# Gaussian-filter edge convolutions followed by graph convolutions over pairs of graphs

A Trainium2 kernel in Tile, and a series of changes to it. Each change is traced through the code, then its result is given.

`sparse_stack` ranks and compacts the edges of each graph into slots, stores them in DRAM scratch tiles, and then walks two layers of graph pairs. For each pair it loads `d`, `j` and `w`, forms Gaussians on the scalar engine, runs the filter matmuls through `ps_x` and `ps_w`, gathers node features through `ps_g`, and multiplies and sums messages on the vector engine. Node updates and the later graph convolutions are Python generators, stepped between the edge stages and sharing the two buffers of tag `"n"` in `ps_n`. Tile's dependency tracking orders conflicting reads and writes, and pool slots are reused tag by tag. A flag from the sparse path decides whether `dense_stack` recomputes everything.

## The inputs

The reference program's inputs, by name, type and shape:

~~~text
x: float32 [128, 64, 128]
adj: float32 [128, 64, 64]
L0_gnn_widths: float32 [20]
L0_gnn_offsets: float32 [20]
L0_gnn_w_in2f: float32 [128, 128]
L0_gnn_fw1: float32 [20, 128]
L0_gnn_fb1: float32 [128]
L0_gnn_fw2: float32 [128, 128]
L0_gnn_fb2: float32 [128]
L0_gnn_ow1: float32 [128, 128]
L0_gnn_ob1: float32 [128]
L0_gnn_ow2: float32 [128, 128]
L0_gnn_ob2: float32 [128]
L1_gnn_W1: float32 [128, 64]
L1_gnn_b1: float32 [128]
L1_gnn_W2: float32 [128, 128]
L1_gnn_b2: float32 [128]
L1_gnn_Wa: float32 [128, 128]
L1_gnn_Wd1: float32 [128, 128]
L1_gnn_bd1: float32 [128]
L1_gnn_Wd2: float32 [128, 128]
L1_gnn_bd2: float32 [128]
L2_gnn_W0: float32 [128, 128]
L2_gnn_b0: float32 [128]
L2_gnn_W1: float32 [128, 128]
L2_gnn_b1: float32 [128]
L2_gnn_W2: float32 [128, 128]
L2_gnn_b2: float32 [128]
L3_gnn_W: float32 [128, 128]
L3_gnn_b: float32 [128]
~~~

## The kernel

This version passes the check below. Parts that the changes do not touch are left out, as marked.

~~~python
from collections import deque
from itertools import chain
from contextlib import ExitStack, nullcontext
import numpy as np
import concourse.bass as bass
import concourse.tile as tile
from concourse import mybir
from concourse.masks import make_identity
from concourse._compat import with_exitstack
F32 = mybir.dt.float32
AF = mybir.ActivationFunctionType
ALU = mybir.AluOpType
AX = mybir.AxisListType
PSUM = bass.MemoryType.PSUM
DRAM = bass.MemoryType.DRAM
P = 128
A = 64
EDGES = A * A
C = 128
CUTOFF = 5.0
NG0 = 20
NG1 = 64
LN_EPS = 1e-5
GCN_EPS = 1e-6
MAGIC = 1.5 * 2.0**23
PI = float(np.pi)
TINY = float(np.finfo(np.float32).tiny)
# ... lines 28 to 31 left out
CAPS = (
# ... lines 33 to 45 left out
LOW = ((22, 22, 22, 21, 21, 22, 21, 20), (25, 25, 25, 25, 24, 24, 24, 23))
EVEN = tuple(tuple(sum(c) for c in caps) for caps in CAPS)
ODD = tuple(
    tuple(sum(c) - c[0] + low for c, low in zip(caps, lows)) for caps, lows in zip(CAPS, LOW)
)
BASES = tuple(
    tuple((sum(c[1:]),) + tuple(sum(c[1:r]) for r in range(1, 8)) for c in caps) for caps in CAPS
)
GSLOTS = tuple(tuple(4 * (a + b) for a, b in zip(*both)) for both in zip(EVEN, ODD))
CHUNKS = tuple(tuple(n // 3 for n in sizes) for sizes in GSLOTS)
MAX_SLOTS, MAX_CHUNK = max(map(max, GSLOTS)), max(map(max, CHUNKS))
ROUNDS = (5, 4, 4, 4, 4, 3, 3, 3)
FAR = -1e30
X_LIMIT = 40.0
def offsets1():
    spacing = np.float32(CUTOFF) / np.float32(NG1 - 1)
    return np.append(np.arange(NG1 - 1, dtype=np.float32) * spacing, np.float32(CUTOFF))
@with_exitstack
def dense_stack(ctx: ExitStack, tc: tile.TileContext, t: dict, out: bass.AP):
    nc = tc.nc
    x, adj = t["x"], t["adj"]
    NB = x.shape[0]
    NP = NB // 2
    GS = 4
    const = ctx.enter_context(tc.tile_pool(name="const", bufs=1))
    dram = ctx.enter_context(tc.tile_pool(name="scratch", bufs=1, space=DRAM))
    edge = ctx.enter_context(tc.tile_pool(name="edge", bufs=3))
    work = ctx.enter_context(tc.tile_pool(name="work", bufs=2))
    node = ctx.enter_context(tc.tile_pool(name="node", bufs=2))
    ps_x = ctx.enter_context(tc.tile_pool(name="ps_x", bufs=2, space=PSUM))
    ps_w = ctx.enter_context(tc.tile_pool(name="ps_w", bufs=2, space=PSUM))
    ps_n = ctx.enter_context(tc.tile_pool(name="ps_n", bufs=2, space=PSUM))
    def dram_ap(ap, offset, dims):
        return bass.AP(tensor=ap.tensor, offset=ap.offset + offset, ap=dims)
    def load_matrix(name, rows=C, queue=nc.scalar):
        w = const.tile([rows, C], F32, name=f"w_{name}")
        queue.dma_start(w, t[name])
        return w
    def load_column(name, queue=nc.scalar):
        b = const.tile([P, 1], F32, name=f"c_{name}")
        queue.dma_start(b, t[name].rearrange("(p o) -> p o", o=1))
        return b
    def load_row(name, times=1, queue=nc.scalar):
        b = const.tile([1, times * C], F32, name=f"r_{name}")
        queue.dma_start(b, dram_ap(t[name], 0, [[0, 1], [0, times], [1, C]]))
        return b
    def loads(n):
# ... lines 93 to 95 left out
        d = edge.tile([P, span], F32, tag="d", name=f"d_{n}")
# ... lines 97 to 101 left out
        w = edge.tile([P, EDGES], F32, tag="w", name=f"w_{n}")
        nc.sync.dma_start(w, dram_ap(weight_dram[layer], b * EDGES, [[0, P], [1, EDGES]]))
        return d, w
    ident = const.tile([P, P], F32, name="ident")
    make_identity(nc, ident)
    ones = const.tile([1, P], F32, name="ones")
    nc.vector.memset(ones, 1.0)
    neg_half = const.tile([P, NP], F32, name="neg_half")
    nc.gpsimd.memset(neg_half, -0.5)
    half_pi = const.tile([P, 1], F32, name="half_pi")
    nc.vector.memset(half_pi, PI / 2)
    x_all = const.tile([P, NP, C], F32, name="x_all")
# ... lines 114 to 116 left out
    rc_dram = dram.tile([NB, EDGES], F32, name="rc_dram")
    a2_dram = dram.tile([NB, EDGES], F32, name="a2_dram")
# ... lines 119 to 121 left out
    for q in range(4):
        cut = slice(q * 1024, (q + 1) * 1024)
        dd = work.tile([NB, 1024], F32, tag="a", name=f"rc_d{q}", bufs=3)
        nc.sync.dma_start(dd, adj_rows[:, cut])
        r = work.tile([NB, 1024], F32, tag="h", name=f"rc_r{q}")
# ... lines 127 to 132 left out
        rc = work.tile([NB, 1024], F32, tag="p", name=f"rc_{q}")
# ... lines 134 to 140 left out
    def act(*args, **kw):
        nonlocal n_act
        n_act += 1
        with tc.issue_after(table.ins) if n_act <= 400 else nullcontext():
            return nc.scalar.activation(*args, **kw)
    neg_off = [const.tile([P, 1], F32, name=f"neg_off{i}") for i in range(2)]
    coeff0 = const.tile([P, 1], F32, name="coeff0")
    width0 = const.tile([P, 1], F32, name="width0")
    fw1 = const.tile([P, 4, C], F32, name="fw1")
# ... lines 150 to 165 left out
    w1t = const.tile([P, 2, C], F32, name="w1t")
    nc.gpsimd.memset(w1t, 0.0)
    def filter_layer(layer):
# ... lines 169 to 194 left out
        p["nb1"] = const.tile([P, 1], F32, name=f"nb1_{layer}")
        nc.vector.tensor_scalar(p["nb1"], p["b1"], -1.0, None, ALU.mult)
        u = ps_n.tile([P, 512], F32, tag="n", name=f"shift_{layer}")
        nc.tensor.matmul(u[:, 0:1], lhsT=p["w2"], rhs=p["b1"], start=True, stop=True)
        p["b2s"] = const.tile([P, 1], F32, name=f"b2s_{layer}")
# ... lines 200 to 205 left out
    def late_constants():
# ... lines 207 to 214 left out
        a_all = g["a"] = const.tile([P, NP, A], F32, name="a_all")
# ... lines 216 to 219 left out
        eye = const.tile([P, A], F32, name="eye")
        nc.vector.tensor_add(eye, ident[:, 0:A], ident[:, A : 2 * A])
        deg = const.tile([P, NP], F32, name="deg")
# ... lines 223 to 227 left out
        g["dinv2"] = const.tile([P, NP], F32, name="dinv2")
        g["dinv3"] = const.tile([P, NP], F32, name="dinv3")
        some = const.tile([P, NP], F32, name="some")
# ... lines 231 to 237 left out
        for i in (2, 3):
            g[f"blk{i}"] = const.tile([P, GS, P], F32, name=f"blk{i}")
            nc.gpsimd.memset(g[f"blk{i}"], 0.0)
            yield
    def layernorm(y, dst, n, name):
        stats = node.tile([P, n, 6], F32, tag=f"st{n}", name=f"st_{name}")
        mv = node.tile([P, n, 2], F32, tag=f"mv{n}", name=f"mv_{name}")
# ... lines 245 to 248 left out
        rstd = node.tile([P, n], F32, tag=f"rs{n}", name=f"rs_{name}")
# ... lines 250 to 259 left out
    def node_before(layer, p):
        w = layers[layer]
        tp = ps_n.tile([P, 512], F32, tag="n", name=f"xT_{layer}_{p}")
        nc.tensor.transpose(tp[:, 0:P], x_all[:, p, :], ident)
        xt = node.tile([P, P], F32, tag="xt", name=f"xt_{layer}_{p}")
        nc.vector.tensor_copy(xt, tp[:, 0:P])
        yield
        yp = ps_n.tile([P, 512], F32, tag="n", name=f"yT_{layer}_{p}")
        nc.tensor.matmul(yp[:, 0:P], lhsT=w["win"], rhs=xt, start=True, stop=True)
        y = node.tile([P, P], F32, tag="y", name=f"y_{layer}_{p}", bufs=3)
# ... lines 270 to 272 left out
    def node_after(layer, p, agg):
        w = layers[layer]
        u = ps_n.tile([P, 512], F32, tag="n", name=f"u_{layer}_{p}")
# ... lines 276 to 278 left out
        a = node.tile([P, P], F32, tag="na", name=f"na_{layer}_{p}")
        act(a, u[:, 0:P], AF.Abs, bias=w["c1"])
        h = node.tile([P, P], F32, tag="nh", name=f"nh_{layer}_{p}")
# ... lines 282 to 289 left out
        o = ps_n.tile([P, 512], F32, tag="n", name=f"o_{layer}_{p}")
        nc.tensor.matmul(o[:, 0:P], lhsT=ones, rhs=w["c2"], start=True, stop=False)
        nc.tensor.matmul(o[:, 0:P], lhsT=h, rhs=w["o2"], start=False, stop=True)
        y = node.tile([P, 1, C], F32, tag="ny", name=f"ny_{layer}_{p}")
# ... lines 294 to 296 left out
    def elu(ps, bias, name, twice=False):
        m = node.tile([P, 512], F32, tag="em", name=f"em_{name}")
        r = node.tile([P, 512], F32, tag="er", name=f"er_{name}")
# ... lines 300 to 310 left out
    def graph_convs(k):
        pairs = slice(k * GS, (k + 1) * GS)
        xs = x_all[:, pairs, :]
        def bank(name):
            ps = ps_n.tile([P, 512], F32, tag="n", name=f"{name}_{k}")
            return ps, ps.rearrange("p (s c) -> p s c", s=GS)
        def normal(i):
# ... lines 318 to 328 left out
            nT = node.tile([P, GS, P], F32, tag=f"nT{i}", name=f"nT{i}_{k}")
# ... lines 330 to 332 left out
        def times(name, lhs, rhs):
            flat, ps = bank(name)
            for s in range(GS):
                nc.tensor.matmul(ps[:, s, :], lhsT=lhs(s), rhs=rhs(s), start=True, stop=True)
            y = node.tile([P, GS, P], F32, tag="gy", name=f"gy_{name}_{k}")
            nc.vector.tensor_copy(y, ps)
            return y
        def biased(name, bias, lhs, rhs):
            flat, ps = bank(name)
            nc.tensor.matmul(flat, lhsT=ones, rhs=bias, start=True, stop=False)
            for s in range(GS):
                nc.tensor.matmul(ps[:, s, :], lhsT=lhs(s), rhs=rhs(s), start=False, stop=s == GS - 1)
            return ps
# ... lines 346 to 349 left out
        xt = node.tile([P, 512], F32, tag="gxt", name=f"gxt_{k}")
# ... lines 351 to 364 left out
        z = node.tile([P, GS, C], F32, tag="gz", name=f"gz2_{k}")
# ... lines 366 to 372 left out
        z = node.tile([P, GS, C], F32, tag="gz", name=f"gz3_{k}")
# ... lines 374 to 379 left out
    half = const.tile([P, 1], F32, name="half")
    nc.vector.memset(half, 0.5)
    neg_one = const.tile([P, 1], F32, name="neg_one")
    nc.vector.memset(neg_one, -1.0)
    def gaussians(n, d):
        w = layers[n // NB]
        act(d, d, AF.Square, bias=w["off"])
        act(d, d, AF.Exp, scale=w["coeff"])
# ... lines 388 to 398 left out
    def weigh(n, k, y, weights):
        v = weights[:, k * 1024 : (k + 1) * 1024].rearrange("f (i j) -> f i j", j=A)
        o = (n % 2) * A
        nc.gpsimd.tensor_tensor(
            v, v, y[:, o : o + A].unsqueeze(1).to_broadcast([P, 16, A]), ALU.mult
        )
    def filter_in(c):
        w = c["w"]
        ps = ps_x.tile([P, 2, 512], F32, tag="x", name=f"px_{c['id']}")
# ... lines 408 to 412 left out
        a = work.tile([P, 2, 512], F32, tag="a", name=f"a_{c['id']}", bufs=3)
# ... lines 414 to 417 left out
    def hidden(c):
        c["h"] = work.tile([P, 2, 512], F32, tag="h", name=f"h_{c['id']}")
        nc.vector.scalar_tensor_tensor(c["h"], c["ps"], c["w"]["nb1"], c["a"], ALU.max, ALU.add)
    def filter_out(c):
        c["pw"] = []
        for j in range(2):
            pw = ps_w.tile([P, 512], F32, tag="w", name=f"pw_{c['id']}_{j}")
            nc.tensor.matmul(pw, lhsT=c["w"]["w2"], rhs=c["h"][:, j, :], start=True, stop=True)
            c["pw"].append(pw)
    def message(c):
        m = work.tile([P, 2, 512], F32, tag="p", name=f"m_{c['id']}")
        for j in range(2):
            nc.vector.scalar_tensor_tensor(
                m[:, j, :], c["pw"][j], c["w"]["b2s"], c["wv"][:, j, :], ALU.add, ALU.mult
            )
        c["m"] = m
    def collect(c):
        nc.vector.tensor_reduce(
            c["av"], c["m"].rearrange("f q (i j) -> f q i j", j=A), AX.X, ALU.add
        )
        if c["done"] is not None:
            background.append(c["done"])
    urgent, background = deque(), deque([late_constants()])
    def run(queue, n):
        while queue and n:
            try:
                next(queue[0])
                n -= 1
            except StopIteration:
                queue.popleft()
    N = 2 * NB
# ... lines 449 to 453 left out
    def then(layer, p, agg):
        yield from node_after(layer, p, agg)
        if layer == 1 and p % GS == GS - 1:
            background.append(graph_convs(p // GS))
# ... lines 458 to 470 left out
    for n in range(N):
# ... lines 472 to 476 left out
        if b % 2 == 0:
            agg = node.tile([P, 2, A], F32, tag="agg", name=f"agg_{layer}_{p}")
# ... lines 479 to 498 left out
def sparse_stack(ctx: ExitStack, tc: tile.TileContext, t: dict, out: bass.AP, flag):
    nc = tc.nc
    x, adj = t["x"], t["adj"]
    NB = x.shape[0]
    NP = NB // 2
    GS = 4
    PACE = 4
    GROUPS = [[slice(GS * q, GS * (q + 1)) for q in range(NP // GS)]]
    GROUPS.append(GROUPS[0][2:] + [slice(0, 4), slice(4, 6), slice(6, 7), slice(7, 8)])
    NS = NP // 8
    const = ctx.enter_context(tc.tile_pool(name="sconst", bufs=1))
    dram = ctx.enter_context(tc.tile_pool(name="sscratch", bufs=1, space=DRAM))
    edge = ctx.enter_context(tc.tile_pool(name="sedge", bufs=2))
    ps_n = ctx.enter_context(tc.tile_pool(name="sps_n", bufs=2, space=PSUM))
    def pair_at(n):
        return n // NP, (n + 8 * (n // NP)) % NP
    def in_order(first, last, engines):
        block = nc.cur_bb.bb.instructions
        start, stop = (
            next(k for k in reversed(range(len(block))) if block[k] is ins) + 1
            for ins in (first, last)
        )
        last_of = {}
        names = {e.engine for e in engines}
        for ins in block[start:stop]:
            if ins.engine not in names:
                continue
            if ins.engine in last_of:
                tc.add_manual_dep(
                    ins, last_of[ins.engine],
                    mybir.DependencyInfo(
                        mybir.DependencyClass.NoSync, mybir.DependencyReason.DATA
                    ),
                    reason="in_order",
                )
            last_of[ins.engine] = ins.name
    ident = const.tile([P, P], F32, name="ident")
    make_identity(nc, ident)
    ones = const.tile([3, P], BF16, name="ones")
    nc.vector.memset(ones, 1.0)
    neg_half = const.tile([P, NP], F32, name="neg_half")
    nc.gpsimd.memset(neg_half, -0.5)
    half_pi = const.tile([P, 1], F32, name="half_pi")
    nc.vector.memset(half_pi, PI / 2)
    half = const.tile([P, 1], F32, name="half")
    nc.vector.memset(half, 0.5)
    one = const.tile([P, 1], F32, name="one")
    nc.vector.memset(one, 1.0)
    ln_eps = const.tile([P, 1], F32, name="ln_eps")
    nc.vector.memset(ln_eps, LN_EPS)
    neg_one = const.tile([P, 1], F32, name="neg_one")
    nc.vector.memset(neg_one, -1.0)
    row_i = const.tile([P, 5], I32, name="row_i")
# ... lines 552 to 558 left out
    columns = const.tile([P, P], F32, name="columns")
    column_i = const.tile([P, P], I32, name="column_i")
    nc.gpsimd.iota(column_i, pattern=[[1, P]], base=0, channel_multiplier=0)
    nc.vector.tensor_copy(columns, column_i)
    row = const.tile([P, 5], F32, name="row")
    nc.vector.tensor_copy(row, row_i)
    near = row[:, 3:4]
    a_all = const.tile([P, NP, A + 1], F32, name="a_all")
    adj_sorted = dram.tile([NB, A, A], F32, name="adj_sorted")
    x_sorted = [dram.tile([NB, n * C], F32, name=f"x_sorted{k}") for k, n in enumerate((48, 16))]
    x_all = const.tile([P, NP, C], F32, name="x_all")
# ... lines 570 to 575 left out
    )
    x_parts = list(zip(parts, (slice(0, 48 * C), slice(48 * C, A * C))))
    spare = x_all[:, NP - 8 :, :].rearrange("i p c -> i (p c)")
    all_ones, row_wide, place_on = (spare[:, k * P : (k + 1) * P] for k in range(3))
    nc.gpsimd.memset(all_ones, 1.0)
    nc.vector.tensor_scalar(row_wide, columns, 0.0, row[:, 0:1], ALU.mult, ALU.add)
    key_of = const.tile([P, 2], F32, name="key_of")
    nc.vector.tensor_scalar(key_of[:, 0:1], row[:, 0:1], 15.5, float(P), ALU.is_gt, ALU.mult)
    nc.vector.tensor_scalar(key_of[:, 1:2], row[:, 0:1], 15.5, 2.0**21, ALU.is_lt, ALU.mult)
    nc.vector.tensor_sub(key_of[:, 1:2], key_of[:, 1:2], row[:, 0:1])
    first = nc.cur_bb.bb.instructions[-1]
    def dram_ap(ap, offset, dims):
        return bass.AP(tensor=ap.tensor, offset=ap.offset + offset, ap=dims)
    def load_matrix(name, rows=C):
        w = const.tile([rows, C], F32, name=f"w_{name}")
        nc.scalar.dma_start(w, t[name])
        return w
    def column(name):
        return t[name].rearrange("(p o) -> p o", o=1)
    def load_column(name):
        b = const.tile([P, 1], F32, name=f"c_{name}")
        nc.scalar.dma_start(b, column(name))
        return b
    def load_terms(name):
        b = const.tile([1, C], F32, name=f"r_{name}")
        nc.scalar.dma_start(b, t[name].rearrange("(o p) -> o p", o=1))
        yield
        part_ = const.tile([1, 3, C], BF16, name=f"p_{name}")
        for i in range(3):
            nc.vector.tensor_copy(part_[:, i, :], b)
            if i < 2:
                nc.vector.tensor_sub(b, b, part_[:, i, :])
            yield
        terms = const.tile([3, GS, C], BF16, name=f"t_{name}")
        for s in range(GS):
            nc.sync.dma_start(terms[:, s, :], part_[0:1].rearrange("o i c -> o (i c)"))
        g["b3"] = terms
    def load_rows(name):
        b = const.tile([P, C], F32, name=f"b_{name}")
        nc.scalar.dma_start(b, dram_ap(t[name], 0, [[0, P], [1, C]]))
        return b
    neg_off = [const.tile([P, 1], F32, name=f"neg_off{i}") for i in range(2)]
    coeff0 = const.tile([P, 1], F32, name="coeff0")
    width0 = const.tile([P, 1], F32, name="width0")
    fw1 = const.tile([P, 3, C], F32, name="fw1")
# ... lines 621 to 623 left out
    for b in range(2):
        for k in range(3):
            at = slice(A * b + NG0 * k, A * b + NG0 * (k + 1))
            nc.scalar.dma_start(fw1[at, k, :], t["L0_gnn_fw1"])
        at = slice(A * b, A * b + 3 * NG0)
        for to, name in ((width0, "L0_gnn_widths"), (neg_off[0], "L0_gnn_offsets")):
            nc.scalar.dma_start(to[at, :], dram_ap(t[name], 0, [[0, 3], [1, NG0], [1, 1]]))
    given = spare[:, 3 * P : 3 * P + 3 * A].rearrange("g (k i) -> g k i", k=3)
    table = const.tile([NB, 2, A], F32, name="table")
    places = [given[:, 2, :], const.tile([NB, A], F32, name="place1")]
    rows_on = const.tile([NB, A], F32, name="rows_on")
    odd = const.tile([P, 5], F32, name="odd")
    nc.gpsimd.memset(odd, 0.0)
    found = const.tile([P, 2, NS], F32, name="found")
    def run(queue, n):
        held = None
        while queue and n:
            try:
                held = next(queue[0])
                n -= 1
            except StopIteration:
                queue.popleft()
        return held
    def wait_steps(n):
        yield from (None for _ in range(n))
    def count(v, pool, total):
        w = pool.tile([NB, A, A - 2], BF16, tag="m", name="halves")
        n, first = A, 0
        while n > 2:
            n //= 2
            to = w[:, :, first : first + n]
            nc.vector.tensor_add(to, v[:, :, 0:n], v[:, :, n : 2 * n])
            v, first = to, first + n
            yield from wait_steps(n // 8)
        nc.vector.tensor_add(total, v[:, :, 0], v[:, :, 1])
    def rank(i, number, pool):
        key = const.tile([NB, A], F32, name=f"key{i}")
        nc.vector.scalar_tensor_tensor(key, number, float(A), order, ALU.mult, ALU.add)
        before = pool.tile([NB, A, A], BF16, tag="m", name=f"before{i}")
# ... lines 663 to 670 left out
        r_i = const.tile([NB, A], I32, name=f"r_i{i}")
        nc.vector.tensor_copy(r_i, key)
        p_i = const.tile([NB, A], I32, name=f"p_i{i}")
        q_i = const.tile([NB, A], I32, name=f"q_i{i}")
        def bits(to, low, high):
            nc.vector.tensor_scalar(p_i, r_i, 3, low, ALU.bitwise_and, ALU.logical_shift_left)
            nc.vector.tensor_scalar(q_i, r_i, 4, high, ALU.bitwise_and, ALU.logical_shift_left)
            nc.vector.tensor_tensor(p_i, p_i, q_i, ALU.bitwise_or)
            nc.vector.tensor_scalar(q_i, r_i, 3, None, ALU.logical_shift_right)
            nc.vector.tensor_tensor(p_i, p_i, q_i, ALU.bitwise_or)
            nc.vector.tensor_copy(to, p_i)
# ... lines 682 to 687 left out
    def crowded(i, number):
        over = big(f"over{i}", 9 * A).rearrange("g (r i) -> g r i", r=9)
        nc.vector.tensor_tensor(
            over, number.unsqueeze(1).to_broadcast([NB, 9, A]),
            caps[:, i, :].unsqueeze(2).to_broadcast([NB, 9, A]), ALU.is_gt,
        )
        crowd = const.tile([NB, 9], F32, name=f"crowd{i}")
        nc.vector.tensor_reduce(crowd, over, AX.X, ALU.add)
        nc.vector.tensor_tensor(crowd, crowd, most, ALU.is_gt)
        nc.vector.tensor_reduce(odd[:, 3 + i : 4 + i], crowd, AX.X, ALU.add)
    tie = const.tile([NB, A], I32, name="tie")
    nc.gpsimd.iota(tie, pattern=[[-1, A]], base=A - 1, channel_multiplier=0)
    order = const.tile([NB, A], F32, name="order")
    nc.vector.tensor_copy(order, tie)
    caps = const.tile([NB, 2, 9], F32, name="caps")
    caps_row = const.tile([1, NS, 2, 9], F32, name="caps_row")
    caps_dram = dram.tile([1, NS * 18], F32, name="caps_dram")
    most = const.tile([NB, 9], F32, name="most")
# ... lines 706 to 710 left out
    with (
        tc.tile_pool(name="count", bufs=2) as pre,
        tc.tile_pool(name="count_ps", bufs=1, space=PSUM) as ps_pre,
    ):
        entries = pre.tile([NB, A, A], F32, name="entries", bufs=1)
        some = pre.tile([NB, A, A], BF16, name="some", bufs=1)
        within = pre.tile([NB, A, A], BF16, name="within", bufs=1)
# ... lines 718 to 727 left out
        total = const.tile([NB, 1], F32, name="total")
        nc.vector.tensor_reduce(total, given[:, 0:2, :], AX.XY, ALU.add)
        nc.vector.tensor_scalar(total, total, key_of[:, 0:1], key_of[:, 1:2], ALU.mult, ALU.add)
        keys = pre.tile([P, P], F32, name="keys", bufs=1)
        nc.vector.tensor_scalar(keys, ident, total, None, ALU.mult)
        keys_ps = ps_pre.tile([P, P], F32, name="keys_ps")
# ... lines 734 to 739 left out
        to = const.tile([NB, 1], U32, name="graph_to")
# ... lines 741 to 751 left out
        below = pre.tile([NB, A * A], BF16, name="below", bufs=1)
# ... lines 753 to 755 left out
    work = ctx.enter_context(tc.tile_pool(name="swork", bufs=2))
    node = ctx.enter_context(tc.tile_pool(name="snode", bufs=2))
    ps_x = ctx.enter_context(tc.tile_pool(name="sps_x", bufs=1, space=PSUM))
    ps_g = ctx.enter_context(tc.tile_pool(name="sps_g", bufs=1, space=PSUM))
    ps_w = ctx.enter_context(tc.tile_pool(name="sps_w", bufs=1, space=PSUM))
    compacting = ctx.enter_context(ExitStack())
    cpt = compacting.enter_context(tc.tile_pool(name="scompact", bufs=1))
# ... lines 763 to 777 left out
    codes = [const.tile([P, A], F32, name=f"code{i}") for i in range(2)]
    code_dram = [dram.tile([NB, A], BF16, name=f"code_dram{i}") for i in range(2)]
    index = const.tile([P, NP], U32, name="index")
    at_row = const.tile([P, NP], U32, name="at_row")
    place_of = const.tile([P, 8], F32, name="place_of")
    def goes_first():
        nc.vector.tensor_scalar(codes[0], places[0], row[:, 2:3], None, ALU.add)
        tp = ps_n.tile([P, 512], F32, tag="n", name="goes_first")
        nc.tensor.transpose(tp[0:A, 0:P], codes[0], ident)
        by_pair = tp[0:A, 0:P].rearrange("i (p b) -> i p b", b=2)
        for b in range(2):
            nc.vector.tensor_copy(place_of[b * A : (b + 1) * A, :], by_pair[:, 0:8, b])
    def goes_to(i):
        if i == 0:
            sorted_ = ps_n.tile([P, 512], F32, tag="n", name="sorted")[:, 0 : 3 * A]
# ... lines 793 to 798 left out
        tp = ps_n.tile([P, 512], F32, tag="n", name=f"goes_t{i}")
# ... lines 800 to 804 left out
        code = const.tile([P, A], BF16, name=f"code_b{i}")
# ... lines 806 to 809 left out
    def find_rows():
        tp = ps_n.tile([P, 512], F32, tag="n", name="graphs")
# ... lines 812 to 820 left out
    perm0 = dram.tile([8, P, A], F32, name="perm0")
    perm = [perm0[p] for p in range(8)]
    perm += [dram.tile([P, A + (p > 15)], F32, name=f"perm{p}") for p in range(8, NP)]
    perm_again = [dram.tile([P, A + 1], F32, name=f"perm_again{p}") for p in range(16)]
    rows1 = [dram.tile([16 * A, 2, 40], F32, name=f"rows{s}") for s in range(NS)]
    slots = {
        (layer, name): [dram.tile([16, GSLOTS[layer][s]], dt, name=f"{name}{layer}_dram{s}") for s in range(NS)]
# ... lines 828 to 831 left out
    def part(s):
        return slice(8 * s, 8 * (s + 1))
    def big(name, n=640):
        return cpt.tile([P, 640], F32, tag="big", name=name, bufs=8)[:, 0:n]
    def scatter(into, rows, at):
        nc.gpsimd.indirect_dma_start(
            out=into, out_offset=bass.IndirectOffsetOnAxis(ap=at, axis=0),
            in_=rows, in_offset=None,
        )
    def permuted(s, again=False):
# ... lines 842 to 857 left out
        if s == 0 and not again:
            goes_first()
            flat = ps_x.tile([P, 2, 512], F32, tag="x", name="permuted0")[:, 0, :]
# ... lines 861 to 877 left out
    def goes_on(s):
        goes[s] = cpt.tile([P, 8], U32, tag="goes", name=f"goes{s}", bufs=3)
        nc.vector.tensor_scalar(goes[s], permuted_rows[s][:, :, A], row[:, 4:5], None, ALU.add)
    def pack(layer, s, d, j):
        caps, bases = CAPS[layer][s], BASES[layer][s]
        even, odds = EVEN[layer][s], ODD[layer][s]
        def packed(name, dt):
            tile_ = cpt.tile([P, max(EVEN[layer])], dt, tag=f"{name}{layer}", name=f"{name}{layer}_{s}")
            return tile_[:, 0:even]
# ... lines 887 to 896 left out
        def store(name, tile_):
            for h, size in enumerate((even, odds)):
                to = dram_ap(slots[layer, name][s], h * even, [[even + odds, 64], [1, size]])
                nc.sync.dma_start(to, tile_[64 * h : 64 * (h + 1), 0:size])
# ... lines 901 to 906 left out
        if layer == 0:
            def sine():
                act(w, dc, AF.Sin, bias=half_pi, scale=PI / (2 * CUTOFF))
            if s == 0:
                sine()
            else:
                yield from wait_steps(6)
                sines.append(sine)
                while sines:
                    yield
            yield from wait_steps(PACE if s else 0)
            (nc.gpsimd if s else nc.vector).tensor_tensor(w, w, w, ALU.mult)
        else:
# ... lines 920 to 923 left out
    def spread_out(work, ahead, every):
        for n, _ in enumerate(work):
            if n % every == 0:
                next(ahead, None)
            yield
        yield from ahead
    def compact(s):
        ahead = iter(())
        if 0 < s < NS - 1:
            ahead = chain(permuted(s + 1), load_x(s + 1))
        if 0 < s < NS - 2:
            load_a(s + 2)
        yield from spread_out(nearest(s), ahead, 2 * PACE)
    def nearest(s):
        if s > 1:
            goes_on(s)
        ad = permuted_rows[s]
        comb = cpt.tile([P, 640], F32, name="comb0") if s == 0 else big(f"comb{s}")
        comb = comb.rearrange("p (r a k) -> p r a k", r=8, a=2)
        top = comb[:, :, 0, :]
        nc.gpsimd.memset(top, FAR)
        at = cpt.tile([P, 8, 40], U16, tag="at", name=f"at{s}", bufs=2)
        nc.gpsimd.memset(at, 0.0)
        same = big(f"same{s}")
        gone = same[:, 0 : 8 * A].rearrange("p (r j) -> p r j", r=8)
        av = ad[:, :, 0:A]
        nc.vector.tensor_scalar(gone, av, 0.0, FAR, ALU.is_equal, ALU.mult)
        nc.vector.tensor_tensor(av, gone, av, ALU.subtract)
        yield
        for k in range(max(ROUNDS)):
            n, more = (sum(rounds > k + i for rounds in ROUNDS) for i in range(2))
            cut = slice(8 * k, 8 * (k + 1))
            for r in range(n):
                nc.vector.max(out=top[:, r, cut], in_=av[:, r, :])
                yield
            for r in range(n):
                nc.vector.max_index(out=at[:, r, cut], in_max=top[:, r, cut], in_values=av[:, r, :])
                yield
            if more:
                now, least = av[:, 0:more], top[:, 0:more, cut.stop - 1 : cut.stop]
                nc.vector.tensor_tensor(
                    gone[:, 0:more], now, least.to_broadcast([P, more, A]), ALU.is_ge
# ... lines 966 to 979 left out
        nc.gpsimd.tensor_copy(comb[:, :, 1, :], at)
        yield from wait_steps(PACE)
        nc.vector.scalar_tensor_tensor(
            equal[:, :, 0:39], equal[:, :, 0:39], 0.0, edges[:, :, 1:40], ALU.is_equal, ALU.mult,
# ... lines 984 to 1004 left out
    def spread_again(s, comb):
        yield from permuted(s, True)
        yield from wait_steps(4)
        goes_on(s)
        yield from spread(s, comb)
    def bounded():
# ... lines 1011 to 1013 left out
        ):
            w1 = big(f"w1_{i}", C)[0:k]
            nc.sync.dma_start(w1, t[w])
            b1 = const.tile([P, 1], F32, name=f"b1_{i}")
            nc.sync.dma_start(b1, column(b))
            loaded.append((w1, b1))
        yield from wait_steps(8 * PACE)
        for i, (w1, b1) in enumerate(loaded):
            nc.vector.scalar_tensor_tensor(w1, w1, -1.0, w1, ALU.mult, ALU.max)
            nc.vector.scalar_tensor_tensor(b1, b1, -1.0, b1, ALU.mult, ALU.max)
            yield from wait_steps(2 * PACE)
            u = ps_n.tile([P, 512], F32, tag="n", name=f"sum_{i}")
            nc.tensor.matmul(u[:, 0:1], lhsT=w1, rhs=one[0 : w1.shape[0]], start=True, stop=True)
            nc.vector.tensor_add(b1, b1, u[:, 0:1])
            nc.vector.tensor_scalar(odd[:, 1 + i : 2 + i], b1, X_LIMIT, None, ALU.is_gt)
            yield from wait_steps(PACE)
    def settle():
        odds = const.tile([P, 3], F32, name="odds")
        edges = const.tile([P, 1], F32, name="edges")
# ... lines 1033 to 1037 left out
        u = ps_n.tile([P, 512], F32, tag="n", name="odd_sum")
        nc.tensor.matmul(u[0:1, 0:3], lhsT=one, rhs=odds, start=True, stop=True)
        sums_ = const.tile([1, 3], F32, name="odd_sums")
        nc.vector.tensor_copy(sums_, u[0:1, 0:3])
        nc.vector.tensor_mul(sums_, sums_, sums_)
        nc.vector.tensor_reduce(sums_[:, 0:1], sums_, AX.X, ALU.add)
        nc.vector.tensor_scalar(flag, sums_[:, 0:1], float(P), None, ALU.min)
    def loads(n, engine=nc.sync):
        yield_, late = later_loads(n, engine)
        late()
        return yield_
    def later_loads(n, engine=nc.sync):
# ... lines 1050 to 1052 left out
        at = (p % 8) * 2 * size
        assert (layer, s) in stored, "slots are read before they are written"
        d = edge.tile([P, MAX_SLOTS], F32, tag="d", name=f"d_{n}", bufs=3)
        j = edge.tile([P, MAX_SLOTS], BF16, tag="j", name=f"j_{n}")
        w = edge.tile([P, MAX_SLOTS], F32, tag="w", name=f"w_{n}")
        def load(to, name, first, n):
            (engine if name == "d" else nc.sync).dma_start(to, dram_ap(slots[layer, name][s], first, [[0, to.shape[0]], [1, n]]))
        third = size // 3
        d = d[:, 0 : size if layer else third]
        for b in range(2):
            rows, first = slice(A * b, A * (b + 1)), at + b * size
            if layer == 1:
                load(d[rows], "d", first, size)
            else:
                for k, end in enumerate((NG0, 2 * NG0, A)):
                    load(d[A * b + NG0 * k : A * b + end], "d", first + k * third, third)
        def late():
            for b in range(2):
                rows, first = slice(A * b, A * (b + 1)), at + b * size
                load(j[rows, 0:size], "j", first, size)
                load(w[rows, 0:size], "w", first, size)
        return (d, j, w), late
    def load_a(s):
        a_pairs = (adj_sorted if s else adj).rearrange("(p b) i j -> (b i) p j", b=2)
        nc.sync.dma_start(a_all[:, part(s), 0:A], a_pairs[:, part(s), :])
    def load_x(s):
        for k, (first, last_) in enumerate(((0, 48), (48, A))):
            from_ = x_sorted[k].rearrange("(p b) (n c) -> b n p c", b=2, c=C)
            for b in range(2):
                at = slice(b * A + first, b * A + last_)
                nc.sync.dma_start(x_all[at, part(s), :], from_[b, :, part(s), :])
                yield
    load_a(0)
    nc.sync.dma_start(x_all[:, part(0), :], x_pairs[:, part(0), :])
    permuted_rows, goes, hots = {}, {}, {}
    side, again0, sines = deque(), [], deque()
# ... lines 1089 to 1091 left out
    w1t = const.tile([P, C], F32, name="w1t")
# ... lines 1093 to 1130 left out
    def bank(name, n=GS):
        ps = ps_n.tile([P, 512], F32, tag="n", name=name)[:, 0 : n * P]
        return ps, ps.rearrange("p (s c) -> p s c", s=n)
    def by_pair(v):
        return v.rearrange("p (s c) -> p s c", c=P)
    def lane(q):
        return q % 2 if GROUPS[1][q].stop - GROUPS[1][q].start == GS else q
    def tiled(name, n, q):
        tag = f"c{q % 2}" if n == GS else f"c_{q}"
        return rings[0].tile([P, n * P], F32, tag=tag, name=f"{name}_{q}", bufs=4)
    def once(name, n, q):
        if n < GS and rings:
            return tiled(name, n, q)
        return node.tile([P, GS * P], F32, tag=name, name=f"{name}_{q}", bufs=1)[:, 0 : n * P]
    def layernorm(y, dst, n, name):
        stats = node.tile([P, GS, 6], F32, tag="st", name=f"st_{name}")[:, 0:n]
        mv = node.tile([P, GS, 2], F32, tag="mv", name=f"mv_{name}")[:, 0:n]
# ... lines 1148 to 1152 left out
        rstd = node.tile([P, GS], F32, tag="rs", name=f"rs_{name}")[:, 0:n]
# ... lines 1154 to 1167 left out
    def node_before(layer, q):
# ... lines 1169 to 1176 left out
        xt = node.tile([P, 512], F32, tag="xt", name=f"xt_{name}", bufs=1)[:, 0 : n * P]
# ... lines 1178 to 1186 left out
        y = node.tile([P, n, C], F32, tag=f"y{n}", name=f"ys_{name}", bufs={GS: 3, 2: 1, 1: 2}[n])
# ... lines 1188 to 1191 left out
    g0 = const.tile([P, 1], F32, name="g0")
# ... lines 1193 to 1195 left out
    u = ps_n.tile([P, 512], F32, tag="n", name="zero_x")
    nc.tensor.matmul(u[:, 0:1], lhsT=fw1[0:32, 0, :], rhs=g0[0:32], start=True, stop=True)
    h0 = const.tile([P, 1], F32, name="h0")
    act(h0, u[:, 0:1], AF.Exp, bias=w["b1"])
    act(h0, h0, AF.Ln, scale=0.5, bias=half)
    u = ps_n.tile([P, 512], F32, tag="n", name="zero_w")
    nc.tensor.matmul(u[:, 0:1], lhsT=w["w2"], rhs=h0, start=True, stop=True)
    run(deque([node_before(0, 0)]), -1)
    for into, (from_, _) in zip(x_sorted, x_parts):
        scatter(into[:, :], from_, to)
    run(deque([compact(0)]), -1)
    zero_filter = const.tile([P, 1], F32, name="zero_filter")
    nc.vector.tensor_add(zero_filter, u[:, 0:1], w["b2"])
    def late_constants():
        yield from load_terms("L3_gnn_b")
        eye = const.tile([P, A], F32, name="eye")
        nc.vector.tensor_add(eye, ident[:, 0:A], ident[:, A : 2 * A])
        deg = const.tile([P, NP], F32, name="deg")
        for s in range(NS):
            part_ = a_all[:, part(s), 0:A]
            yield from wait_steps(PACE - 2)
            nc.vector.tensor_add(part_, part_, eye.unsqueeze(1).to_broadcast([P, 8, A]))
            yield
            nc.vector.tensor_reduce(deg[:, part(s)], part_, AX.X, ALU.add)
            yield
        g["dinv2"] = const.tile([P, NP], F32, name="dinv2")
        g["dinv3"] = const.tile([P, NP], F32, name="dinv3")
        some = const.tile([P, NP], F32, name="some")
        nc.vector.tensor_scalar(some, deg, 0.0, None, ALU.is_gt)
        nc.vector.tensor_scalar(g["dinv2"], deg, TINY, None, ALU.max)
        nc.vector.tensor_scalar(g["dinv3"], deg, GCN_EPS, None, ALU.add)
        for i in (2, 3):
            dinv = g[f"dinv{i}"]
            for s in range(NS):
                yield from wait_steps(PACE)
                nc.gpsimd.tensor_tensor(dinv[:, part(s)], dinv[:, part(s)], neg_half[:, 0:8], ALU.pow)
        yield from wait_steps(PACE)
        nc.vector.tensor_mul(g["dinv2"], g["dinv2"], some)
    zblk = const.tile([P, GS, P], F32, name="zblk")
    nc.gpsimd.memset(zblk, 0.0)
    def zero_share(q, agg):
        n = agg.shape[1]
        rows = zero_rows.pop(q)
        for b in range(2):
            at = slice(b * A, (b + 1) * A)
            nc.vector.tensor_scalar(zblk[at, :, at], rows[at], 0.0, None, ALU.is_equal)
        yield
        _, ps = bank(f"zT_{q}", n)
        for s in range(n):
            nc.tensor.transpose(ps[:, s, :], zblk[:, s, :], ident)
        yield True
        zt = by_pair(once("zt", n, q))
        act(zt, ps, AF.Copy)
        yield
        _, ps = bank(f"zs_{q}", n)
        y = feats[0, q]
        for s in range(n):
            nc.tensor.matmul(ps[:, s, :], lhsT=y[:, s, :], rhs=zt[:, s, :], start=True, stop=True)
        yield True
        nc.vector.scalar_tensor_tensor(agg, ps, zero_filter, agg, ALU.mult, ALU.add)
        yield
    def load_nodes(layer, q):
        first, n = GROUPS[layer][q].start, GROUPS[layer][q].stop - GROUPS[layer][q].start
        codes = node.tile([P, GS * P], BF16, tag="cb", name=f"cb_{layer}_{q}")[:, 0 : n * P]
        nc.sync.dma_start(codes, dram_ap(code_dram[layer], first * P, [[0, P], [1, n * P]]))
        node_codes[layer, q] = codes
        if layer == 0:
            rows = node.tile([P, GS, A], F32, tag="zr", name=f"zr_{q}")
            for s in range(GS):
                nc.sync.dma_start(rows[:, s, :], perm[first + s][:, 0:A])
            zero_rows[q] = rows
    zero_rows, node_codes = {}, {}
    def node_after(layer, q, agg):
# ... lines 1269 to 1274 left out
        elif q < len(GROUPS[1]) - 1:
            yield
# ... lines 1277 to 1290 left out
        yield
        nc.vector.scalar_tensor_tensor(h, h, 0.0, a, ALU.max, ALU.add)
        yield
        _, ps = bank(f"o_{name}", n)
# ... lines 1295 to 1332 left out
    def scaled(i, q):
        pairs, blk = GROUPS[1][q], blocks[lane(q)]
        dinv = g[f"dinv{i}"]
        for h in range(2):
            at = slice(h * A, (h + 1) * A)
            nc.gpsimd.tensor_tensor(
                blk[at, :, at], a_all[at, pairs, 0:A],
                dinv[at, pairs].unsqueeze(2).to_broadcast([A, blk.shape[1], A]), ALU.mult,
            )
    def normal(i, q, nT):
        pairs, blk = GROUPS[1][q], blocks[lane(q)]
        n = blk.shape[1]
        _, ps = bank(f"nT{i}_{q}", n)
        for s in range(n):
            nc.tensor.transpose(ps[:, s, :], blk[:, s, :], ident)
        yield True
        dinv = g[f"dinv{i}"][:, pairs]
        nc.vector.tensor_mul(nT, ps, dinv.unsqueeze(2).to_broadcast([P, n, P]))
    def copy(to, ps, q):
        act(to, ps, AF.Copy)
    normals = {}
    def normals_of(q):
        for i in (2, 3):
            scaled(i, q)
            yield from wait_steps(4)
            at = GROUPS[1][q].start - GS
            nT = small[i][:, at : at + blocks[q].shape[1], :]
            yield from normal(i, q, nT)
            yield
            normals[i, q] = nT
    def graph_convs(q):
        pairs = GROUPS[1][q]
        xs = x_all[:, pairs, :]
        n = xs.shape[1]
        def times(name, lhs, rhs):
            _, ps = bank(f"{name}_{q}", n)
            for s in range(n):
                nc.tensor.matmul(ps[:, s, :], lhsT=lhs(s), rhs=rhs(s), start=True, stop=True)
            yield True
            y = by_pair(tiled(f"gy_{name}", n, q))
            copy(y, ps, q)
            yield
            return y
        if n == GS:
            scaled(2, q)
            yield from wait_steps(2)
# ... lines 1379 to 1383 left out
        copy(xt, flat, q)
        nc.gpsimd.tensor_tensor(xs, xs, g["b2"].unsqueeze(1).to_broadcast([P, n, C]), ALU.add)
        yield
        flat, _ = bank(f"gh0_{q}", n)
# ... lines 1388 to 1420 left out
        flat, ps = bank(f"o3_{q}", n)
        nc.tensor.matmul(
            flat, lhsT=ones, rhs=g["b3"][:, 0:n, :].rearrange("i s c -> i (s c)"),
            start=True, stop=False,
        )
# ... lines 1426 to 1428 left out
        z = by_pair(tiled("gz3", n, q))
        nc.vector.scalar_tensor_tensor(z, ps, 0.0, xs, ALU.max, ALU.add)
        yield
        yield from layernorm(z, z, n, f"3_{q}")
        if pairs.start < 8:
            b = 2 * pairs.start
            nc.sync.dma_start(out[b : b + 2 * n].rearrange("(s b) n c -> (b n) s c", b=2), z)
        else:
            stores.append(store_rows(pairs, z))
    def store_rows(pairs, z):
        for s, p in enumerate(range(pairs.start, pairs.stop)):
            scatter(out_rows, z[:, s, :], at_row[:, p : p + 1])
            yield
    def gaussians(n, step):
        d, w = slot_data[n][0], layers[n // NP]
        if step == 0:
            act(d, d, AF.Square, scale=-1.0, bias=w["off"])
        else:
            act(d, d, AF.Exp, scale=w["coeff"])
    def one_hot(n):
        _, j, wt = slot_data[n]
        layer, p = pair_at(n)
        size = GSLOTS[layer][p // 8]
        hots[n] = edge.tile([P, MAX_SLOTS], F32, tag="hot", name=f"hot_{n}")
        nc.vector.scalar_tensor_tensor(
            hots[n][:, 0:size], j[:, 0:size], near, wt[:, 0:size], ALU.is_equal, ALU.mult
        )
    def filter_in(c):
        w, k, n = c["w"], c["k"], c["size"]
        d = slot_data[c["n"]][0]
        ps = ps_x.tile([P, 2, 512], F32, tag="x", name=f"px_{c['id']}")
# ... lines 1460 to 1465 left out
        h = work.tile([P, 2, MAX_CHUNK], F32, tag="h", name=f"h_{c['id']}", bufs=3)
        c["h"] = h[:, :, 0:n]
        act(c["h"], ps[:, :, 0:n], AF.Exp, bias=w["b1"])
    def softplus(c):
        act(c["h"], c["h"], AF.Ln, scale=0.5, bias=half)
    def filter_out(c):
        ps = ps_w.tile([P, 2, 512], F32, tag="w", name=f"pw_{c['id']}")
        c["pw"] = ps[:, :, 0 : c["size"]]
        for b in range(2):
            nc.tensor.matmul(
                c["pw"][:, b, :], lhsT=c["w"]["w2"], rhs=c["h"][:, b, :], start=True, stop=True
            )
    def gather(c):
        ps = ps_g.tile([P, 2, 512], F32, tag="g", name=f"pg_{c['id']}")
# ... lines 1480 to 1488 left out
        g_ = work.tile([P, 2, MAX_CHUNK], F32, tag="g", name=f"g_{c['id']}")
        c["g"] = g_[:, :, 0:n]
        act(c["g"], ps[:, :, 0:n], AF.Copy)
    def message(c):
        n, k, size = c["n"], c["k"], c["size"]
        if k == 0:
            m = work.tile([P, 2 * MAX_SLOTS], F32, tag="m", name=f"m_{n}")
# ... lines 1496 to 1502 left out
    def slot_sums(c, m):
# ... lines 1504 to 1507 left out
        if s == 0:
            n = GROUPS[layer][q].stop - GROUPS[layer][q].start
            agg = node.tile([P, GS, P], F32, tag="agg", name=f"agg_{layer}_{q}")
# ... lines 1511 to 1535 left out
    def gathering():
# ... lines 1537 to 1543 left out
        for i in range(2):
            crowded(i, table[:, 1 - i, :])
            yield from wait_steps(2 * PACE)
        yield from bounded()
        while side:
# ... lines 1549 to 1552 left out
    N = 2 * NP
# ... lines 1554 to 1565 left out
    def ahead(n):
        layer, p = pair_at(n + GS)
        for q, group in enumerate(GROUPS[layer]):
            if group.start == p:
                befores.append(node_before(layer, q))
    owing = None
    def slot(queue):
        nonlocal owing
        before, owing = owing, None
        held = run(queue, 1)
        if before is not None and before is not queue:
            run(before, 1)
        if held:
            owing = queue
# ... lines 1580 to 1583 left out
    for i in range(3 * N + 2):
# ... lines 1585 to 1590 left out
        if i == 3 * (NP + 5):
            assert not early and not side and not convs[0], "edges are still to be gathered"
            compacting.close()
            rings.append(ctx.enter_context(tc.tile_pool(name="srings", bufs=4)))
            for q in (0, 1, *small_groups):
                group = GROUPS[1][q]
                blocks[q] = rings[0].tile(
# ... lines 1598 to 1600 left out
            small[2] = by_pair(node.tile([P, GS * P], F32, tag="zt", name="small2", bufs=1))
# ... lines 1602 to 1652 left out
def tile_gnn_stack(ctx: ExitStack, tc: tile.TileContext, t: dict, out: bass.AP):
    nc = tc.nc
    keep = ctx.enter_context(tc.tile_pool(name="keep", bufs=1))
    flag = keep.tile([1, 1], I32, name="flag")
    sparse_stack(tc, t, out, flag)
    general = nc.values_load(flag[0:1, 0:1], min_val=0, max_val=P)
    with tc.If(general > 0):
        dense_stack(tc, t, out)
_TRANSPOSED = ["L1_gnn_W1", "L1_gnn_W2", "L1_gnn_Wa", "L1_gnn_Wd1", "L1_gnn_Wd2", "L3_gnn_W"]
def kernel(**inputs):
# ... lines 1663 to 1671 left out
    for name, a in given.items():
        a = np.ascontiguousarray(a)
        arrays[f"in_{name}_dram"] = a
        t[name] = nc.dram_tensor(
            f"in_{name}_dram", a.shape, mybir.dt.from_np(a.dtype), kind="ExternalInput"
        ).ap()
    out = nc.dram_tensor("out_0_dram", given["x"].shape, F32, kind="ExternalOutput").ap()
# ... lines 1679 to 1683 left out
~~~

## The check

Each version is built for the chip and then run in the instruction-level simulator with its race detector on. The run must end, and the outputs must be finite and agree with the reference within bounds. A version can fail by a data race (a PSUM bank conflict among them), a semaphore race, a deadlock, NaN or inf, wrong values, a read of memory that it has not written, or a refusal by the build. The simulator fills memory that was never written with NaN and refuses most reads of bytes that still belong to an earlier tile. Tile gives a tile its slot at its first write; tiles of one tag take their slots in the order in which the code first writes them, while other ready work may be reordered; a deadlock over slots is found when the kernel is built.

## Change 1, to the kernel above

~~~diff
--- before.py
+++ after.py
@@ -623,11 +623,11 @@
     nc.vector.memset(width0, 1.0)
     for b in range(2):
         for k in range(3):
-            at = slice(A * b + NG0 * k, A * b + NG0 * (k + 1))
+            at = slice(A * b + k, A * b + 3 * NG0, 3)
             nc.scalar.dma_start(fw1[at, k, :], t["L0_gnn_fw1"])
         at = slice(A * b, A * b + 3 * NG0)
         for to, name in ((width0, "L0_gnn_widths"), (neg_off[0], "L0_gnn_offsets")):
-            nc.scalar.dma_start(to[at, :], dram_ap(t[name], 0, [[0, 3], [1, NG0], [1, 1]]))
+            nc.scalar.dma_start(to[at, :], dram_ap(t[name], 0, [[1, NG0], [0, 3], [1, 1]]))
     given = spare[:, 3 * P : 3 * P + 3 * A].rearrange("g (k i) -> g k i", k=3)
     table = const.tile([NB, 2, A], F32, name="table")
     places = [given[:, 2, :], const.tile([NB, A], F32, name="place1")]
@@ -1059,13 +1059,17 @@
             (engine if name == "d" else nc.sync).dma_start(to, dram_ap(slots[layer, name][s], first, [[0, to.shape[0]], [1, n]]))
         third = size // 3
         d = d[:, 0 : size if layer else third]
+        if n < 3:
+            nc.gpsimd.memset(d, 0.0)
         for b in range(2):
             rows, first = slice(A * b, A * (b + 1)), at + b * size
             if layer == 1:
                 load(d[rows], "d", first, size)
             else:
-                for k, end in enumerate((NG0, 2 * NG0, A)):
-                    load(d[A * b + NG0 * k : A * b + end], "d", first + k * third, third)
+                engine.dma_start(
+                    d[A * b : A * b + 3 * NG0],
+                    dram_ap(slots[layer, "d"][s], first, [[0, NG0], [third, 3], [1, third]]),
+                )
         def late():
             for b in range(2):
                 rows, first = slice(A * b, A * (b + 1)), at + b * size
~~~

The change interleaves the three thirds across partitions in `fw1`, `width0`, `neg_off[0]` and the layer-0 load of `d`, which becomes one DMA per half, and adds a memset of `d` for `n < 3`. Two things are to be checked: whether rows 60 to 63 of each half of every layer-0 `d` are validly written when read, and whether those four buffers agree on each partition's term, `zero_x` included.

Tag `"d"` in `edge` has `bufs=3`, so `d_0`, `d_1` and `d_2` take three slots and `d_3` takes the one `d_0` gives up. The new load writes `d[A * b : A * b + 3 * NG0]`, which is partitions 0 to 59 and 64 to 123. `nc.gpsimd.memset(d, 0.0)` covers 60 to 63 and 124 to 127 only when `n < 3`. For n = 3 nothing writes those eight rows, yet `act(d, d, AF.Square, scale=-1.0, bias=w["off"])` reads all 128 partitions. The bytes still belong to `d_0`, so the read is refused. A chip would find finite leftovers in rows that carry no weight, since the version it starts from keeps distances there.

At the second place, partition 64b + 3g + k holds row g of block k, width and offset g, and third k, so the four buffers agree. `fw1[0:32, 0, :]`, however, now reaches only partitions 0, 3, ..., 30 of block 0, eleven terms of twenty. That shortened sum stops nothing; values are compared only with finished outputs.

Verdict: it reads memory that it has not written, or goes out of bounds.

Result: the version read memory that it had not written, or went out of bounds.

~~~text
RuntimeError: Attempt to read data for sbuf tensor d_3_962 (id: 133) accessed memory that's potentially conflicting with
  - d_0_787 (line 1055, id: 104)
~~~

## Change 2, to the kernel above

~~~diff
--- before.py
+++ after.py
@@ -623,11 +623,11 @@
     nc.vector.memset(width0, 1.0)
     for b in range(2):
         for k in range(3):
-            at = slice(A * b + NG0 * k, A * b + NG0 * (k + 1))
+            at = slice(A * b + k, A * b + 3 * NG0, 3)
             nc.scalar.dma_start(fw1[at, k, :], t["L0_gnn_fw1"])
         at = slice(A * b, A * b + 3 * NG0)
         for to, name in ((width0, "L0_gnn_widths"), (neg_off[0], "L0_gnn_offsets")):
-            nc.scalar.dma_start(to[at, :], dram_ap(t[name], 0, [[0, 3], [1, NG0], [1, 1]]))
+            nc.scalar.dma_start(to[at, :], dram_ap(t[name], 0, [[1, NG0], [0, 3], [1, 1]]))
     given = spare[:, 3 * P : 3 * P + 3 * A].rearrange("g (k i) -> g k i", k=3)
     table = const.tile([NB, 2, A], F32, name="table")
     places = [given[:, 2, :], const.tile([NB, A], F32, name="place1")]
~~~

The change places the rows of `fw1` for each `k` at every third partition and loads `width0` and `neg_off[0]` with each value repeated three times in succession. Two things are to be checked: whether the `zero_x` matmul over `fw1[0:32, 0, :]` and `g0[0:32]` sums every term that matters, and whether the partition order of `fw1`, `width0` and `neg_off[0]` is the one in which `later_loads` fills `d`.

With `at = slice(A * b + k, A * b + 3 * NG0, 3)`, row g of `L0_gnn_fw1` for block k lies on partition 64b + 3g + k. The matmul over `fw1[0:32, 0, :]` therefore meets block 0 on partitions 0, 3, ..., 30, which is terms 0 to 10. Terms 11 to 19 lie on partitions 33 to 57, outside the sum, which goes through `h0` into `zero_filter`.

`[[1, NG0], [0, 3], [1, 1]]` gives partition 3g + k the width and offset g, matching `fw1`. `later_loads` still issues `load(d[A * b + NG0 * k : A * b + end], "d", first + k * third, third)`: partitions 0 to 19 receive third 0, 20 to 39 third 1, and 40 to 63 third 2.

Block 0 has its weights on partitions 0, 3, ..., 57. Seven of these hold distances of third 0, seven of third 1 and six of third 2. A slot of third 0 thus sums thirteen of its twenty Gaussians from other slots' distances. Every byte is written and ordered, so the layer-0 filters come out finite and wrong.

Verdict: it gives wrong values.

Result: the version gave wrong values.

~~~text
output 0 (128, 64, 128): relative error 3.184e-02 (under 2e-2 is asked for); farthest at (19, 6, 54): -0.6915823817253113 for -0.5113469958305359
~~~

## Change 3, to the kernel above

~~~diff
--- before.py
+++ after.py
@@ -534,8 +534,8 @@
             last_of[ins.engine] = ins.name
     ident = const.tile([P, P], F32, name="ident")
     make_identity(nc, ident)
-    ones = const.tile([3, P], BF16, name="ones")
-    nc.vector.memset(ones, 1.0)
+    ones = const.tile([P, P], BF16, name="ones")
+    nc.gpsimd.memset(ones, 1.0)
     neg_half = const.tile([P, NP], F32, name="neg_half")
     nc.gpsimd.memset(neg_half, -0.5)
     half_pi = const.tile([P, 1], F32, name="half_pi")
@@ -586,15 +586,16 @@
     first = nc.cur_bb.bb.instructions[-1]
     def dram_ap(ap, offset, dims):
         return bass.AP(tensor=ap.tensor, offset=ap.offset + offset, ap=dims)
+    queue = [nc.scalar]
     def load_matrix(name, rows=C):
         w = const.tile([rows, C], F32, name=f"w_{name}")
-        nc.scalar.dma_start(w, t[name])
+        queue[0].dma_start(w, t[name])
         return w
     def column(name):
         return t[name].rearrange("(p o) -> p o", o=1)
     def load_column(name):
         b = const.tile([P, 1], F32, name=f"c_{name}")
-        nc.scalar.dma_start(b, column(name))
+        queue[0].dma_start(b, column(name))
         return b
     def load_terms(name):
         b = const.tile([1, C], F32, name=f"r_{name}")
@@ -606,9 +607,10 @@
             if i < 2:
                 nc.vector.tensor_sub(b, b, part_[:, i, :])
             yield
-        terms = const.tile([3, GS, C], BF16, name=f"t_{name}")
+        terms = const.tile([P, GS, C], BF16, name=f"t_{name}")
+        nc.gpsimd.memset(terms, 0.0)
         for s in range(GS):
-            nc.sync.dma_start(terms[:, s, :], part_[0:1].rearrange("o i c -> o (i c)"))
+            nc.sync.dma_start(terms[0:3, s, :], part_[0:1].rearrange("o i c -> o (i c)"))
         g["b3"] = terms
     def load_rows(name):
         b = const.tile([P, C], F32, name=f"b_{name}")
~~~

The change widens `ones` and `terms` from three partitions to `P`, sets `ones` and zeroes `terms` on `nc.gpsimd`, and lets `load_matrix` and `load_column` issue through `queue[0]`. Two things are to be checked: whether every matmul that takes `ones` has a right operand on the same partitions, and whether `terms` holds the parts in rows 0 to 2 and zeros elsewhere when `o3` reads it.

The printed matmul that takes `ones` in `sparse_stack` is the one into `flat` for `o3`, with `lhsT=ones` and `rhs=g["b3"][:, 0:n, :]`. `ones` is now `[P, P]` and `terms`, stored as `g["b3"]`, is `[P, GS, C]`, so both operands span 128 partitions. Any other matmul over all of the old `ones` would have needed a three-row right operand, and `terms` is the one such operand that the printed lines build. The memset writes 1.0 into every row of `ones`. Neither tile grows along the free dimension: 128 BF16 columns for `ones`, GS * C for `terms`.

`nc.gpsimd.memset(terms, 0.0)` covers all 128 rows, and then four DMAs write `terms[0:3, s, :]`, one for each s. They overlap the memset's bytes, so Tile makes them wait for it, and the `o3` read waits for all five writes. Rows 0 to 2 then hold the three BF16 parts of the bias and rows 3 to 127 hold zero, so each output column sums three parts and 125 zeros.

`load_terms` keeps its yields, so `g["b3"]` is set at the same step. `queue[0]` is `nc.scalar`, the queue these loads already used.

Verdict: it passes the check.

Result: the version passed the check.

## Change 4, to the kernel above

~~~diff
--- before.py
+++ after.py
@@ -623,7 +623,7 @@
     nc.vector.memset(width0, 1.0)
     for b in range(2):
         for k in range(3):
-            at = slice(A * b + NG0 * k, A * b + NG0 * (k + 1))
+            at = slice(A * b + k, A * b + 3 * NG0, 3)
             nc.scalar.dma_start(fw1[at, k, :], t["L0_gnn_fw1"])
         at = slice(A * b, A * b + 3 * NG0)
         for to, name in ((width0, "L0_gnn_widths"), (neg_off[0], "L0_gnn_offsets")):
@@ -941,9 +941,11 @@
         comb = cpt.tile([P, 640], F32, name="comb0") if s == 0 else big(f"comb{s}")
         comb = comb.rearrange("p (r a k) -> p r a k", r=8, a=2)
         top = comb[:, :, 0, :]
-        nc.gpsimd.memset(top, FAR)
         at = cpt.tile([P, 8, 40], U16, tag="at", name=f"at{s}", bufs=2)
-        nc.gpsimd.memset(at, 0.0)
+        for k in range(min(ROUNDS), max(ROUNDS)):
+            r = sum(rounds > k for rounds in ROUNDS)
+            nc.vector.memset(top[:, r:, 8 * k : 8 * (k + 1)], FAR)
+            nc.vector.memset(at[:, r:, 8 * k : 8 * (k + 1)], 0.0)
         same = big(f"same{s}")
         gone = same[:, 0 : 8 * A].rearrange("p (r j) -> p r j", r=8)
         av = ad[:, :, 0:A]
@@ -1059,13 +1061,17 @@
             (engine if name == "d" else nc.sync).dma_start(to, dram_ap(slots[layer, name][s], first, [[0, to.shape[0]], [1, n]]))
         third = size // 3
         d = d[:, 0 : size if layer else third]
+        if n < 3:
+            nc.gpsimd.memset(d, 0.0)
         for b in range(2):
             rows, first = slice(A * b, A * (b + 1)), at + b * size
             if layer == 1:
                 load(d[rows], "d", first, size)
             else:
-                for k, end in enumerate((NG0, 2 * NG0, A)):
-                    load(d[A * b + NG0 * k : A * b + end], "d", first + k * third, third)
+                engine.dma_start(
+                    d[A * b : A * b + 3 * NG0],
+                    dram_ap(slots[layer, "d"][s], first, [[0, NG0], [third, 3], [1, third]]),
+                )
         def late():
             for b in range(2):
                 rows, first = slice(A * b, A * (b + 1)), at + b * size
~~~

The change interleaves `fw1` and the layer-0 load of `d` by thirds, adds a memset of `d` for `n < 3`, and narrows the memsets of `top` and `at` to entries past each row's rounds. Two things are to be checked: whether `fw1`, `d`, `width0` and `neg_off[0]` agree on each partition's term, and whether rows 60 to 63 of each half of every layer-0 `d` are validly written when read.

`fw1` now has row g of block k on partition 64b + 3g + k, and `[[0, NG0], [third, 3], [1, third]]` puts third k of the distances on that same partition. `width0` and `neg_off[0]` still load with `[[0, 3], [1, NG0], [1, 1]]`, so within a half each partition p below 60 holds value p mod 20. Partition 3 carries `fw1` row 1 of block 0 but offset 3. The four buffers disagree, which would make the layer-0 filters wrong.

Tag `"d"` has `bufs=3`: `d_0`, `d_1` and `d_2` fill the slots, and `d_3` takes the one that `d_0` leaves. Each layer-0 load ends at `A * b + 3 * NG0`, so it writes 60 rows of a half's 64. Partitions 60 to 63 and 124 to 127 are written by the memset only under `n < 3`. `gaussians` with n = 3 runs `act(d, d, AF.Square, scale=-1.0, bias=w["off"])` over all partitions and reads eight rows whose bytes are still `d_0`'s. That read is refused while the layer is under way, before any output exists to show the wrong offsets.

Verdict: it reads memory that it has not written, or goes out of bounds.

Result: the version read memory that it had not written, or went out of bounds.

~~~text
RuntimeError: Attempt to read data for sbuf tensor d_3_966 (id: 133) accessed memory that's potentially conflicting with
  - d_0_789 (line 1057, id: 104)
~~~
